# A change to a kernel

A Trainium2 kernel in Tile for eight cores. Each change is traced through the code before it is run; then its result is given, and at the end why.

## The inputs

From the reference program:

~~~python
kernel_name = 'mk_adj_ffn_d1_adj_r2_b35186'
~~~

The reference program's inputs, by name, type and shape, before any split over the cores:

~~~text
x: bfloat16 [10000, 128]
adj: bfloat16 [10000, 10000]
L0_gnn_item_feat: bfloat16 [10000, 128]
L0_gnn_W_item: bfloat16 [128, 128]
L0_gnn_b_item: bfloat16 [128]
L0_gnn_W_user: bfloat16 [128, 128]
L0_gnn_b_user: bfloat16 [128]
L0_ffn_Wg: bfloat16 [128, 8]
L0_ffn_bg: bfloat16 [8]
L0_ffn_bias: bfloat16 [8]
L0_ffn_W1: bfloat16 [8, 128, 256]
L0_ffn_b1: bfloat16 [8, 256]
L0_ffn_W2: bfloat16 [8, 256, 128]
L0_ffn_b2: bfloat16 [8, 128]
~~~

## The kernel

This version passes the check below.

~~~python
import concourse.tile as tile
from concourse import mybir, bass
from concourse.expressions import smin, smax
from concourse.masks import make_identity
BF = mybir.dt.bfloat16
F32 = mybir.dt.float32
U32 = mybir.dt.uint32
ACTF = mybir.ActivationFunctionType
ALU = mybir.AluOpType
R = 1264
PRE = 112
QW = 2496
GROUPS = [(0, 128), (112, 512), (624, 512), (1136, 128)]
CHUNKS = [[(0, 20), (20, 19)], [(0, 10), (10, 10), (20, 10), (30, 9)],
          [(0, 10), (10, 10), (20, 10), (30, 9)], [(0, 20), (20, 19)]]
TILE0 = [0, 1, 5, 9]
EPS = 1e-5
def input_shard_spec():
    return {}
def kernel(tc, ins, outs):
    nc = tc.nc
    adj, x, F = ins["adj"], ins["x"], ins["L0_gnn_item_feat"]
    out = outs[0]
    pid = nc.sync.partition_id()
    pid_a = nc.scalar.partition_id()
    row0 = nc.sync.snap(smax(pid * R - PRE, 0), min_val=0, max_val=7 * R - PRE)
    rowN = nc.sync.snap(pid * R, min_val=0, max_val=7 * R)
    f0 = nc.scalar.snap(smin(pid_a * 5, 34), min_val=0, max_val=34)
    from contextlib import ExitStack
    with ExitStack() as es:
        cpool = es.enter_context(tc.sbuf_pool(name="const", bufs=1))
        apool = es.enter_context(tc.sbuf_pool(name="adjp", bufs=3))
        tpool = es.enter_context(tc.sbuf_pool(name="tp", bufs=2))
        wpool = es.enter_context(tc.sbuf_pool(name="work", bufs=2))
        hpool = es.enter_context(tc.sbuf_pool(name="hid", bufs=4))
        ps_g = es.enter_context(tc.psum_pool(name="psg", bufs=2))
        ps_h = es.enter_context(tc.psum_pool(name="psh", bufs=2))
        ps_y = es.enter_context(tc.psum_pool(name="psy", bufs=2))
        ps_m = es.enter_context(tc.psum_pool(name="psm", bufs=2))
        def C(shape, dt, name):
            return cpool.tile(shape, dt, name=name)
        ident = C([128, 128], BF, "ident")
        make_identity(nc, ident[:])
        iota = C([128, 8], F32, "iota")
        for e in range(8):
            nc.gpsimd.memset(iota[:, e:e + 1], float(e))
        mhalf = C([128, 10], F32, "mhalf")
        nc.gpsimd.memset(mhalf[:], -0.5)
        fsh = C([128, 12, 128], BF, "fsh")
        nc.gpsimd.memset(fsh[:, 10:12, :], 0.0)
        w4 = C([128, 2, 128], BF, "w4")
        nc.scalar.dma_start(out=w4[:, 0, :], in_=ins["L0_gnn_W_item"][:, :])
        for a in range(4):
            src = F[bass.ds(f0 * 64 + a * QW, 320), :].rearrange("(j i t) d -> i j (t d)", j=5, t=2)
            nc.scalar.dma_start(out=fsh[32 * a:32 * a + 32, 0:10, :].rearrange("p (j t) d -> p j (t d)", t=2), in_=src)
        nc.scalar.dma_start(out=fsh[96:104, 10:12, :], in_=F[4 * QW:10000, :].rearrange("(i t) d -> i t d", t=2))
        bi = C([128, 128], BF, "bi")
        nc.gpsimd.dma_start(out=bi[:], in_=ins["L0_gnn_b_item"][None, :].broadcast_to([128, 128]))
        xt = C([128, 10, 128], BF, "xt")
        nc.sync.dma_start(out=xt[:, 0, :], in_=x[bass.ds(row0, 128), :])
        nc.sync.dma_start(out=xt[:, 1:10, :], in_=x[bass.ds(rowN, 1152), :].rearrange("(j p) d -> p j d", p=128))
        nc.gpsimd.dma_start(out=w4[:, 1, :], in_=ins["L0_gnn_W_user"][:, :])
        brow = C([17, 128], BF, "brow")
        nc.gpsimd.dma_start(out=brow[0:16, :], in_=ins["L0_ffn_b1"][:, :].rearrange("e (c p) -> (e c) p", c=2))
        nc.gpsimd.dma_start(out=brow[16:17, :], in_=ins["L0_gnn_b_user"][None, :])
        b2 = C([8, 128], BF, "b2")
        nc.gpsimd.dma_start(out=b2[:], in_=ins["L0_ffn_b2"][:, :])
        wg = C([128, 8], BF, "wg")
        nc.gpsimd.dma_start(out=wg[:], in_=ins["L0_ffn_Wg"][:, :])
        gb2 = C([128, 2, 8], BF, "gb2")
        nc.gpsimd.dma_start(out=gb2[:, 0, :], in_=ins["L0_ffn_bg"][None, :].broadcast_to([128, 8]))
        nc.gpsimd.dma_start(out=gb2[:, 1, :], in_=ins["L0_ffn_bias"][None, :].broadcast_to([128, 8]))
        gb = C([128, 8], F32, "gb")
        nc.gpsimd.tensor_add(out=gb[:], in0=gb2[:, 0, :], in1=gb2[:, 1, :])
        zt = C([128, 40, 64], BF, "zt")
        nc.gpsimd.memset(zt[:], 0.0)
        W1 = C([128, 8, 256], BF, "W1")
        W2 = C([128, 16, 128], BF, "W2")
        hall = C([128, 8, 1280], BF, "hall")
        recv = [C([128, 8, n], BF, f"recv{i}") for i, (_, n) in enumerate(GROUPS)]
        WT = C([128, 2, 128], BF, "WT")
        for i in range(2):
            p = ps_m.tile([128, 128], BF, name="tp_ps")
            nc.tensor.transpose(p[:], w4[:, i, :], ident[:])
            nc.scalar.copy(out=WT[:, i, :], in_=p[:])
        fT = C([128, 12, 128], BF, "fT")
        for k in range(3):
            p = ps_m.tile([128, 4, 128], BF, name="tp_ps")
            for q in range(4):
                nc.tensor.transpose(p[:, q, :], fsh[:, 4 * k + q, :], ident[:])
            nc.scalar.copy(out=fT[:, 4 * k:4 * k + 4, :], in_=p[:])
        hsh = C([128, 1280], BF, "hsh")
        h39 = C([128, 2, 128], BF, "h39")
        for k in range(3):
            p = ps_h.tile([128, 4, 128], F32, name="ph")
            for q in range(4):
                nc.tensor.matmul(p[:, q, :], lhsT=fT[:, 4 * k + q, :], rhs=WT[:, 0, :], start=True, stop=True)
            n = 4 if k < 2 else 2
            nc.vector.tensor_tensor(out=hsh[:, 512 * k:512 * k + 128 * n].rearrange("p (s d) -> p s d", d=128),
                                    in0=p[:, 0:n, :], in1=bi[:].unsqueeze(1).broadcast_to([128, n, 128]), op=ALU.add)
            if k == 2:
                nc.vector.tensor_tensor(out=h39[:], in0=p[:, 2:4, :],
                                        in1=bi[:].unsqueeze(1).broadcast_to([128, 2, 128]), op=ALU.add)
        with tc.collective(replica_groups=[list(range(8))], shared_outs=[hall[:]] + [r[:] for r in recv], sems=5) as cc:
            inc = cc.remote_dma_broadcast_einops(hall[:], hsh[:], remote_sem=cc.sems[0], repeat="R p f -> S p R f")
            cc.wait_inc(cc.sems[0], inc, acquire=[hall[:]])
            def hblk(b, t):
                s, j = (b // 5, b % 5) if b < 35 else (7, b - 34)
                return hall[:, s, (j * 2 + t) * 128:(j * 2 + t + 1) * 128]
            def layernorm(src, nt, tag):
                st = wpool.tile([128, nt, 6], F32, name=f"st{tag}")
                mv = wpool.tile([128, nt, 2], F32, name=f"mv{tag}")
                for j in range(nt):
                    nc.vector.bn_stats(out=st[:, j, :], in_=src(j))
                for j in range(nt):
                    nc.vector.bn_aggr(out=mv[:, j, :], in_=st[:, j, :])
                rs = wpool.tile([128, nt, 2], F32, name=f"rs{tag}")
                nc.gpsimd.tensor_scalar(out=mv[:, :, 1:2], in0=mv[:, :, 1:2], scalar1=EPS, scalar2=None, op0=ALU.add)
                nc.gpsimd.tensor_tensor(out=rs[:, :, 0:1], in0=mv[:, :, 1:2], in1=mhalf[:, 0:nt].unsqueeze(2), op=ALU.pow)
                nc.vector.scalar_tensor_tensor(out=rs[:, :, 1:2], in0=mv[:, :, 0:1], scalar=-1.0, in1=rs[:, :, 0:1], op0=ALU.mult, op1=ALU.mult)
                xn = wpool.tile([128, nt, 128], BF, name=f"xn{tag}")
                for j in range(nt):
                    nc.scalar.activation(out=xn[:, j, :], in_=src(j), func=ACTF.Identity, bias=rs[:, j, 1:2], scale=rs[:, j, 0:1])
                return xn
            def transpose_tiles(xn, nt, dst):
                for k in range(0, nt, 4):
                    m = min(4, nt - k)
                    p = ps_m.tile([128, m, 128], BF, name="tp_ps")
                    for q in range(m):
                        nc.tensor.transpose(p[:, q, :], xn[:, k + q, :], ident[:])
                    nc.scalar.copy(out=dst[:, k * 128:(k + m) * 128].rearrange("p (s d) -> p s d", d=128), in_=p[:])
            xnT = C([128, 1280], BF, "xnT")
            xn1 = layernorm(lambda j: xt[:, j, :], 10, "a")
            transpose_tiles(xn1, 10, xnT)
            b1T = C([128, 17], F32, "b1T")
            p = ps_m.tile([128, 17], BF, name="tp_ps")
            nc.tensor.transpose(p[:], brow[:], ident[0:17, 0:17])
            nc.scalar.copy(out=b1T[:], in_=p[:])
            TZ = C([128, 40, 64], BF, "TZ")
            def row(goff):
                return row0 if goff == 0 else rowN + (goff - PRE)
            for g, (goff, U) in enumerate(GROUPS):
                nt, nblk = U // 128, U // 32
                G = ps_g.tile([128, U], F32, name="G")
                nc.tensor.matmul(G[:], lhsT=WT[:, 1, :], rhs=xnT[:, TILE0[g] * 128:TILE0[g] * 128 + U], start=True, stop=False)
                for ci, (b0, nb) in enumerate(CHUNKS[g]):
                    at = apool.tile([128, nblk, nb * 64], BF, name="at")
                    for a in range(4):
                        c0 = a * QW + b0 * 64
                        nc.sync.dma_start(out=at[32 * a:32 * a + 32],
                                          in_=adj[bass.ds(row(goff), U), c0:c0 + nb * 64].rearrange("(n u) j -> u n j", u=32))
                    if g == 0 and ci == 0:
                        nc.sync.dma_start(out=zt[96:128, 0:4, 0:16],
                                          in_=adj[bass.ds(row0, 128), 4 * QW:10000].rearrange("(n u) j -> u n j", u=32))
                        nc.sync.dma_start(out=zt[96:128, 4:40, 0:16],
                                          in_=adj[bass.ds(rowN, 1152), 4 * QW:10000].rearrange("(n u) j -> u n j", u=32))
                        nc.scalar.dma_start(out=W1[:], in_=ins["L0_ffn_W1"][:, :, :].rearrange("e d h -> d e h"))
                        nc.scalar.dma_start(out=W2[:], in_=ins["L0_ffn_W2"][:, :, :].rearrange("e (c p) d -> p (e c) d", p=128))
                    T = tpool.tile([128, nblk, nb, 32, 2], BF, name="T")
                    half = (nb + 1) // 2
                    for s0, s1 in ((0, half), (half, nb)):
                        nc.vector.transpose(T[:, :, s0:s1].rearrange("p n b u t -> p n (b u t)").bitcast(U32),
                                            at[:, :, s0 * 64:s1 * 64].bitcast(U32))
                    for b in range(nb):
                        for t in range(2):
                            nc.tensor.matmul(G[:], lhsT=hblk(b0 + b, t), rhs=T[:, :, b, :, t], start=False, stop=False)
                    if g == 0 and ci == 0:
                        nc.vector.transpose(TZ[:].rearrange("p n j -> p (n j)").bitcast(U32),
                                            zt[:].rearrange("p n j -> p (n j)").bitcast(U32))
                TZv = TZ[:].rearrange("p n (u t) -> p n u t", t=2)
                for t in range(2):
                    nc.tensor.matmul(G[:], lhsT=h39[:, t, :], rhs=TZv[:, TILE0[g] * 4:TILE0[g] * 4 + nblk, :, t], start=False, stop=(t == 1))
                rT = wpool.tile([128, U], BF, name="rT")
                nc.scalar.activation(out=rT[:], in_=G[:], func=ACTF.Relu, bias=b1T[:, 16:17], scale=1.0)
                pr = ps_m.tile([128, nt, 128], BF, name="tp_ps")
                for j in range(nt):
                    nc.tensor.transpose(pr[:, j, :], rT[:, j * 128:(j + 1) * 128], ident[:])
                x1 = wpool.tile([128, nt, 128], F32, name="x1")
                nc.vector.tensor_tensor(out=x1[:], in0=xt[:, TILE0[g]:TILE0[g] + nt, :], in1=pr[:], op=ALU.add)
                xn2 = layernorm(lambda j: x1[:, j, :], nt, "b")
                xT2 = wpool.tile([128, U], BF, name="xT2")
                transpose_tiles(xn2, nt, xT2)
                pl = ps_m.tile([128, nt, 8], F32, name="tp_ps")
                for j in range(nt):
                    nc.tensor.matmul(pl[:, j, :], lhsT=xT2[:, j * 128:(j + 1) * 128], rhs=wg[:], start=True, stop=True)
                L = wpool.tile([128, nt, 8], F32, name="L")
                nc.vector.tensor_tensor(out=L[:], in0=pl[:], in1=gb[:].unsqueeze(1).broadcast_to([128, nt, 8]), op=ALU.add)
                M8 = wpool.tile([128, nt, 8], F32, name="M8")
                I8 = wpool.tile([128, nt, 8], U32, name="I8")
                for j in range(nt):
                    nc.vector.max(out=M8[:, j, :], in_=L[:, j, :])
                    nc.vector.max_index(out=I8[:, j, :], in_max=M8[:, j, :], in_values=L[:, j, :])
                IF = wpool.tile([128, nt, 2], F32, name="IF")
                nc.vector.tensor_copy(out=IF[:], in_=I8[:, :, 0:2])
                ws = wpool.tile([128, nt, 4], F32, name="ws")
                nc.vector.tensor_sub(out=ws[:, :, 0:1], in0=M8[:, :, 1:2], in1=M8[:, :, 0:1])
                nc.scalar.activation(out=ws[:, :, 3:4], in_=ws[:, :, 0:1], func=ACTF.Sigmoid)
                nc.vector.tensor_scalar(out=ws[:, :, 2:3], in0=ws[:, :, 3:4], scalar1=-1.0, scalar2=1.0, op0=ALU.mult, op1=ALU.add)
                cb = wpool.tile([128, 2, nt, 8], F32, name="cb")
                for q in range(2):
                    nc.vector.tensor_tensor(out=cb[:, q], in0=iota[:].unsqueeze(1).broadcast_to([128, nt, 8]),
                                            in1=IF[:, :, q:q + 1].broadcast_to([128, nt, 8]), op=ALU.is_equal)
                    nc.vector.tensor_tensor(out=cb[:, q], in0=cb[:, q], in1=ws[:, :, 2 + q:3 + q].broadcast_to([128, nt, 8]), op=ALU.mult)
                c = wpool.tile([128, nt, 8], F32, name="c")
                nc.vector.tensor_add(out=c[:], in0=cb[:, 0], in1=cb[:, 1])
                cbf = wpool.tile([128, nt, 8], BF, name="cbf")
                nc.vector.tensor_copy(out=cbf[:], in_=c[:])
                pc = ps_m.tile([8, U], BF, name="tp_ps")
                for j in range(nt):
                    nc.tensor.transpose(pc[:, j * 128:(j + 1) * 128], cbf[:, j, :], ident[:])
                cT = wpool.tile([8, U], BF, name="cT")
                nc.scalar.copy(out=cT[:], in_=pc[:])
                pb = ps_m.tile([128, nt, 128], F32, name="tp_ps")
                for j in range(nt):
                    nc.tensor.matmul(pb[:, j, :], lhsT=cT[:, j * 128:(j + 1) * 128], rhs=b2[:], start=True, stop=True)
                nc.vector.tensor_tensor(out=x1[:], in0=x1[:], in1=pb[:], op=ALU.add)
                o = wpool.tile([128, nt, 128], BF, name="o")
                for e in range(8):
                    hs = []
                    for k in range(2):
                        ph = ps_h.tile([128, U], F32, name="ph")
                        nc.tensor.matmul(ph[:], lhsT=W1[:, e, k * 128:(k + 1) * 128], rhs=xT2[:], start=True, stop=True)
                        h = hpool.tile([128, U], BF, name="h")
                        nc.scalar.activation(out=h[:], in_=ph[:], func=ACTF.Relu, bias=b1T[:, 2 * e + k:2 * e + k + 1], scale=1.0)
                        hs.append(h)
                    py = ps_y.tile([128, nt, 128], F32, name="py")
                    for j in range(nt):
                        for k in range(2):
                            nc.tensor.matmul(py[:, j, :], lhsT=hs[k][:, j * 128:(j + 1) * 128], rhs=W2[:, 2 * e + k, :], start=(k == 0), stop=(k == 1))
                    for j in range(nt):
                        nc.vector.scalar_tensor_tensor(out=(o if e == 7 else x1)[:, j, :], in0=py[:, j, :], scalar=c[:, j, e:e + 1],
                                                       in1=x1[:, j, :], op0=ALU.mult, op1=ALU.add)
                inc = cc.remote_dma_broadcast_einops(recv[g][:], o[:].rearrange("p j d -> p (j d)"), remote_sem=cc.sems[1 + g], repeat="R p f -> S p R f")
                cc.wait_inc(cc.sems[1 + g], inc, acquire=[recv[g][:]])
                for r in range(8):
                    if g == 0:
                        if r == 0:
                            continue
                        nc.sync.dma_start(out=out[r * R - PRE:r * R, :], in_=recv[g][0:112, r, :])
                    else:
                        lo = r * R - PRE + goff
                        nc.sync.dma_start(out=out[lo:lo + U, :].rearrange("(j p) d -> p j d", p=128),
                                          in_=recv[g][:, r, :].rearrange("p (j d) -> p j d", d=128))
~~~

## The check

Each version is built for the chip and then run in the instruction-level simulator with its race detector on. The run must end, and the outputs must be finite and agree with the reference within bounds. A version can fail by a data race, a semaphore race, a deadlock, NaN or inf, wrong values, a read of memory that it has not written, or a refusal by the build. The simulator fills memory that was never written with NaN and refuses most reads of bytes that still belong to an earlier tile. Tile gives a tile its slot at its first write; tiles of one tag take their slots in the order in which the code first writes them, while other ready work may be reordered; a deadlock over slots is found when the kernel is built.

## Change 1, to the kernel above

~~~diff
--- before.py
+++ after.py
@@ -1,243 +1,353 @@
+from contextlib import ExitStack
 import concourse.tile as tile
-from concourse import mybir, bass
-from concourse.expressions import smin, smax
-from concourse.masks import make_identity
+from concourse import bass, mybir
+from concourse.expressions import smax
+from concourse.libnrt import CoreAddress, get_dma_mask_from_physical, logical_to_physical_core_id
 BF = mybir.dt.bfloat16
 F32 = mybir.dt.float32
 U32 = mybir.dt.uint32
 ACTF = mybir.ActivationFunctionType
 ALU = mybir.AluOpType
+POOL = mybir.EngineType.Pool
 R = 1264
 PRE = 112
 QW = 2496
-GROUPS = [(0, 128), (112, 512), (624, 512), (1136, 128)]
-CHUNKS = [[(0, 20), (20, 19)], [(0, 10), (10, 10), (20, 10), (30, 9)],
-          [(0, 10), (10, 10), (20, 10), (30, 9)], [(0, 20), (20, 19)]]
-TILE0 = [0, 1, 5, 9]
+Q3 = 8720
+N = 10000
 EPS = 1e-5
+GROUPS = [[0, 1], [2, 3], [4, 5], [6, 7], [8, 9]]
+UNITS = [(0, 10), (10, 10), (20, 10), (30, 10)]
 def input_shard_spec():
     return {}
 def kernel(tc, ins, outs):
+    import numpy as np
     nc = tc.nc
     adj, x, F = ins["adj"], ins["x"], ins["L0_gnn_item_feat"]
     out = outs[0]
     pid = nc.sync.partition_id()
-    pid_a = nc.scalar.partition_id()
-    row0 = nc.sync.snap(smax(pid * R - PRE, 0), min_val=0, max_val=7 * R - PRE)
     rowN = nc.sync.snap(pid * R, min_val=0, max_val=7 * R)
-    f0 = nc.scalar.snap(smin(pid_a * 5, 34), min_val=0, max_val=34)
-    from contextlib import ExitStack
+    rowP = nc.sync.snap(smax(pid * R - PRE, 0), min_val=0, max_val=7 * R - PRE)
     with ExitStack() as es:
         cpool = es.enter_context(tc.sbuf_pool(name="const", bufs=1))
-        apool = es.enter_context(tc.sbuf_pool(name="adjp", bufs=3))
-        tpool = es.enter_context(tc.sbuf_pool(name="tp", bufs=2))
+        apool = es.enter_context(tc.sbuf_pool(name="adjp", bufs=6))
+        tpool = es.enter_context(tc.sbuf_pool(name="tp", bufs=6))
         wpool = es.enter_context(tc.sbuf_pool(name="work", bufs=2))
-        hpool = es.enter_context(tc.sbuf_pool(name="hid", bufs=4))
         ps_g = es.enter_context(tc.psum_pool(name="psg", bufs=2))
         ps_h = es.enter_context(tc.psum_pool(name="psh", bufs=2))
         ps_y = es.enter_context(tc.psum_pool(name="psy", bufs=2))
         ps_m = es.enter_context(tc.psum_pool(name="psm", bufs=2))
         def C(shape, dt, name):
             return cpool.tile(shape, dt, name=name)
+        id_d = nc.inline_tensor(np.eye(128, dtype=mybir.dt.np(BF)), name="ident_d")
+        io_d = nc.inline_tensor(np.tile(np.arange(8, dtype=np.float32), (128, 1)), name="iota_d")
         ident = C([128, 128], BF, "ident")
-        make_identity(nc, ident[:])
         iota = C([128, 8], F32, "iota")
-        for e in range(8):
-            nc.gpsimd.memset(iota[:, e:e + 1], float(e))
+        xt = C([128, 10, 128], BF, "xt")
+        w2 = C([128, 2, 128], BF, "w2")
+        ft = C([128, 40, 260], BF, "ft")
+        bi = C([128, 128], BF, "bi")
+        bu = C([1, 128], BF, "bu")
+        ones = C([1, 128], BF, "ones")
+        zer = C([1, 130], BF, "zer")
+        brow = C([16, 128], BF, "brow")
+        b2 = C([8, 128], BF, "b2")
+        wg = C([128, 8], BF, "wg")
+        gb2 = C([128, 2, 8], BF, "gb2")
+        gb = C([128, 8], F32, "gb")
+        W1 = C([128, 8, 256], BF, "W1")
+        W2 = C([128, 16, 128], BF, "W2")
         mhalf = C([128, 10], F32, "mhalf")
         nc.gpsimd.memset(mhalf[:], -0.5)
-        fsh = C([128, 12, 128], BF, "fsh")
-        nc.gpsimd.memset(fsh[:, 10:12, :], 0.0)
-        w4 = C([128, 2, 128], BF, "w4")
-        nc.scalar.dma_start(out=w4[:, 0, :], in_=ins["L0_gnn_W_item"][:, :])
-        for a in range(4):
-            src = F[bass.ds(f0 * 64 + a * QW, 320), :].rearrange("(j i t) d -> i j (t d)", j=5, t=2)
-            nc.scalar.dma_start(out=fsh[32 * a:32 * a + 32, 0:10, :].rearrange("p (j t) d -> p j (t d)", t=2), in_=src)
-        nc.scalar.dma_start(out=fsh[96:104, 10:12, :], in_=F[4 * QW:10000, :].rearrange("(i t) d -> i t d", t=2))
-        bi = C([128, 128], BF, "bi")
+        nc.vector.memset(ft[:, :, 0:2], 1.0)
+        nc.vector.memset(ft[:, :, 258:260], 1.0)
+        nc.vector.memset(ones[:], 1.0)
+        nc.vector.memset(zer[:], 0.0)
+        recv = [C([128, 7, len(g) * 128], BF, f"recv{i}") for i, g in enumerate(GROUPS)]
+        def urows(t):
+            if t < 8:
+                return (rowN + (t // 2) * 256 + t % 2, 2, 128)
+            return (rowN + 1024, 1, 128) if t == 8 else (rowP, 1, PRE)
+        nc.scalar.dma_start(out=ident[:], in_=id_d[:, :])
+        nc.scalar.dma_start(out=w2[:, 0, :], in_=ins["L0_gnn_W_item"][:, :])
+        nc.scalar.dma_start(out=w2[:, 1, :], in_=ins["L0_gnn_W_user"][:, :])
+        def load_f(q):
+            b0, nb = UNITS[q]
+            for a in range(4):
+                n = 9 if (q == 3 and a < 3) else nb
+                c0 = a * QW + b0 * 64 if (a < 3 or b0 < 20) else Q3 + (b0 - 20) * 64
+                nc.scalar.dma_start(out=ft[32 * a:32 * a + 32, b0:b0 + n, 2:258],
+                                    in_=F[c0:c0 + n * 64, :].rearrange("(b i t) d -> i b (t d)", i=32, t=2))
+            if b0 == 20:
+                nc.gpsimd.memset(ft[96:120, 20, :], 0.0)
+        chunks = {}
+        def load_chunk(t, c):
+            at = apool.tile([128, 4, 1280], BF, name="at")
+            r0, step, cnt = urows(t)
+            for a in range(4):
+                n = 1216 if (c == 1 and a < 3) else 1280
+                c0 = a * QW + c * 1280 if (a < 3 or c == 0) else Q3
+                if t < 9:
+                    src = adj[bass.ds(r0, 128, step=step) if step > 1 else bass.ds(r0, 128), c0:c0 + n]
+                    nc.sync.dma_start(out=at[32 * a:32 * a + 32, :, 0:n], in_=src.rearrange("(n u) j -> u n j", u=32))
+                else:
+                    src = adj[bass.ds(r0, 96), c0:c0 + n]
+                    nc.sync.dma_start(out=at[32 * a:32 * a + 32, 0:3, 0:n], in_=src.rearrange("(n u) j -> u n j", u=32))
+                    nc.sync.dma_start(out=at[32 * a:32 * a + 16, 3, 0:n], in_=adj[bass.ds(r0 + 96, 16), c0:c0 + n])
+            chunks[t, c] = at
+        load_f(0)
+        for k in range(4):
+            nc.sync.dma_start(out=xt[:, 2 * k:2 * k + 2, :], in_=x[bass.ds(rowN + 256 * k, 256), :].rearrange("(p j) d -> p j d", j=2))
+        load_chunk(0, 0)
+        load_f(1)
+        nc.sync.dma_start(out=xt[:, 8, :], in_=x[bass.ds(rowN + 1024, 128), :])
+        nc.vector.memset(xt[96:128, 9, :], 0.0)
+        nc.sync.dma_start(out=xt[0:PRE, 9, :], in_=x[bass.ds(rowP, PRE), :])
+        load_chunk(0, 1)
+        load_f(2)
+        load_f(3)
         nc.gpsimd.dma_start(out=bi[:], in_=ins["L0_gnn_b_item"][None, :].broadcast_to([128, 128]))
-        xt = C([128, 10, 128], BF, "xt")
-        nc.sync.dma_start(out=xt[:, 0, :], in_=x[bass.ds(row0, 128), :])
-        nc.sync.dma_start(out=xt[:, 1:10, :], in_=x[bass.ds(rowN, 1152), :].rearrange("(j p) d -> p j d", p=128))
-        nc.gpsimd.dma_start(out=w4[:, 1, :], in_=ins["L0_gnn_W_user"][:, :])
-        brow = C([17, 128], BF, "brow")
-        nc.gpsimd.dma_start(out=brow[0:16, :], in_=ins["L0_ffn_b1"][:, :].rearrange("e (c p) -> (e c) p", c=2))
-        nc.gpsimd.dma_start(out=brow[16:17, :], in_=ins["L0_gnn_b_user"][None, :])
-        b2 = C([8, 128], BF, "b2")
-        nc.gpsimd.dma_start(out=b2[:], in_=ins["L0_ffn_b2"][:, :])
-        wg = C([128, 8], BF, "wg")
+        nc.gpsimd.dma_start(out=bu[:], in_=ins["L0_gnn_b_user"][None, :])
         nc.gpsimd.dma_start(out=wg[:], in_=ins["L0_ffn_Wg"][:, :])
-        gb2 = C([128, 2, 8], BF, "gb2")
         nc.gpsimd.dma_start(out=gb2[:, 0, :], in_=ins["L0_ffn_bg"][None, :].broadcast_to([128, 8]))
         nc.gpsimd.dma_start(out=gb2[:, 1, :], in_=ins["L0_ffn_bias"][None, :].broadcast_to([128, 8]))
-        gb = C([128, 8], F32, "gb")
-        nc.gpsimd.tensor_add(out=gb[:], in0=gb2[:, 0, :], in1=gb2[:, 1, :])
-        zt = C([128, 40, 64], BF, "zt")
-        nc.gpsimd.memset(zt[:], 0.0)
-        W1 = C([128, 8, 256], BF, "W1")
-        W2 = C([128, 16, 128], BF, "W2")
-        hall = C([128, 8, 1280], BF, "hall")
-        recv = [C([128, 8, n], BF, f"recv{i}") for i, (_, n) in enumerate(GROUPS)]
+        nc.gpsimd.dma_start(out=iota[:], in_=io_d[:, :])
+        nc.gpsimd.dma_start(out=brow[:], in_=ins["L0_ffn_b1"][:, :].rearrange("e (c p) -> (e c) p", c=2))
+        nc.gpsimd.dma_start(out=b2[:], in_=ins["L0_ffn_b2"][:, :])
         WT = C([128, 2, 128], BF, "WT")
+        p = ps_m.tile([128, 2, 128], BF, name="m_ps")
         for i in range(2):
-            p = ps_m.tile([128, 128], BF, name="tp_ps")
-            nc.tensor.transpose(p[:], w4[:, i, :], ident[:])
-            nc.scalar.copy(out=WT[:, i, :], in_=p[:])
-        fT = C([128, 12, 128], BF, "fT")
-        for k in range(3):
-            p = ps_m.tile([128, 4, 128], BF, name="tp_ps")
-            for q in range(4):
-                nc.tensor.transpose(p[:, q, :], fsh[:, 4 * k + q, :], ident[:])
-            nc.scalar.copy(out=fT[:, 4 * k:4 * k + 4, :], in_=p[:])
-        hsh = C([128, 1280], BF, "hsh")
-        h39 = C([128, 2, 128], BF, "h39")
-        for k in range(3):
-            p = ps_h.tile([128, 4, 128], F32, name="ph")
-            for q in range(4):
-                nc.tensor.matmul(p[:, q, :], lhsT=fT[:, 4 * k + q, :], rhs=WT[:, 0, :], start=True, stop=True)
-            n = 4 if k < 2 else 2
-            nc.vector.tensor_tensor(out=hsh[:, 512 * k:512 * k + 128 * n].rearrange("p (s d) -> p s d", d=128),
-                                    in0=p[:, 0:n, :], in1=bi[:].unsqueeze(1).broadcast_to([128, n, 128]), op=ALU.add)
-            if k == 2:
-                nc.vector.tensor_tensor(out=h39[:], in0=p[:, 2:4, :],
-                                        in1=bi[:].unsqueeze(1).broadcast_to([128, 2, 128]), op=ALU.add)
-        with tc.collective(replica_groups=[list(range(8))], shared_outs=[hall[:]] + [r[:] for r in recv], sems=5) as cc:
-            inc = cc.remote_dma_broadcast_einops(hall[:], hsh[:], remote_sem=cc.sems[0], repeat="R p f -> S p R f")
-            cc.wait_inc(cc.sems[0], inc, acquire=[hall[:]])
-            def hblk(b, t):
-                s, j = (b // 5, b % 5) if b < 35 else (7, b - 34)
-                return hall[:, s, (j * 2 + t) * 128:(j * 2 + t + 1) * 128]
-            def layernorm(src, nt, tag):
-                st = wpool.tile([128, nt, 6], F32, name=f"st{tag}")
-                mv = wpool.tile([128, nt, 2], F32, name=f"mv{tag}")
-                for j in range(nt):
-                    nc.vector.bn_stats(out=st[:, j, :], in_=src(j))
-                for j in range(nt):
-                    nc.vector.bn_aggr(out=mv[:, j, :], in_=st[:, j, :])
-                rs = wpool.tile([128, nt, 2], F32, name=f"rs{tag}")
-                nc.gpsimd.tensor_scalar(out=mv[:, :, 1:2], in0=mv[:, :, 1:2], scalar1=EPS, scalar2=None, op0=ALU.add)
-                nc.gpsimd.tensor_tensor(out=rs[:, :, 0:1], in0=mv[:, :, 1:2], in1=mhalf[:, 0:nt].unsqueeze(2), op=ALU.pow)
-                nc.vector.scalar_tensor_tensor(out=rs[:, :, 1:2], in0=mv[:, :, 0:1], scalar=-1.0, in1=rs[:, :, 0:1], op0=ALU.mult, op1=ALU.mult)
-                xn = wpool.tile([128, nt, 128], BF, name=f"xn{tag}")
-                for j in range(nt):
-                    nc.scalar.activation(out=xn[:, j, :], in_=src(j), func=ACTF.Identity, bias=rs[:, j, 1:2], scale=rs[:, j, 0:1])
-                return xn
-            def transpose_tiles(xn, nt, dst):
-                for k in range(0, nt, 4):
-                    m = min(4, nt - k)
-                    p = ps_m.tile([128, m, 128], BF, name="tp_ps")
-                    for q in range(m):
-                        nc.tensor.transpose(p[:, q, :], xn[:, k + q, :], ident[:])
-                    nc.scalar.copy(out=dst[:, k * 128:(k + m) * 128].rearrange("p (s d) -> p s d", d=128), in_=p[:])
-            xnT = C([128, 1280], BF, "xnT")
-            xn1 = layernorm(lambda j: xt[:, j, :], 10, "a")
-            transpose_tiles(xn1, 10, xnT)
-            b1T = C([128, 17], F32, "b1T")
-            p = ps_m.tile([128, 17], BF, name="tp_ps")
-            nc.tensor.transpose(p[:], brow[:], ident[0:17, 0:17])
-            nc.scalar.copy(out=b1T[:], in_=p[:])
-            TZ = C([128, 40, 64], BF, "TZ")
-            def row(goff):
-                return row0 if goff == 0 else rowN + (goff - PRE)
-            for g, (goff, U) in enumerate(GROUPS):
-                nt, nblk = U // 128, U // 32
-                G = ps_g.tile([128, U], F32, name="G")
-                nc.tensor.matmul(G[:], lhsT=WT[:, 1, :], rhs=xnT[:, TILE0[g] * 128:TILE0[g] * 128 + U], start=True, stop=False)
-                for ci, (b0, nb) in enumerate(CHUNKS[g]):
-                    at = apool.tile([128, nblk, nb * 64], BF, name="at")
-                    for a in range(4):
-                        c0 = a * QW + b0 * 64
-                        nc.sync.dma_start(out=at[32 * a:32 * a + 32],
-                                          in_=adj[bass.ds(row(goff), U), c0:c0 + nb * 64].rearrange("(n u) j -> u n j", u=32))
-                    if g == 0 and ci == 0:
-                        nc.sync.dma_start(out=zt[96:128, 0:4, 0:16],
-                                          in_=adj[bass.ds(row0, 128), 4 * QW:10000].rearrange("(n u) j -> u n j", u=32))
-                        nc.sync.dma_start(out=zt[96:128, 4:40, 0:16],
-                                          in_=adj[bass.ds(rowN, 1152), 4 * QW:10000].rearrange("(n u) j -> u n j", u=32))
-                        nc.scalar.dma_start(out=W1[:], in_=ins["L0_ffn_W1"][:, :, :].rearrange("e d h -> d e h"))
-                        nc.scalar.dma_start(out=W2[:], in_=ins["L0_ffn_W2"][:, :, :].rearrange("e (c p) d -> p (e c) d", p=128))
-                    T = tpool.tile([128, nblk, nb, 32, 2], BF, name="T")
-                    half = (nb + 1) // 2
-                    for s0, s1 in ((0, half), (half, nb)):
-                        nc.vector.transpose(T[:, :, s0:s1].rearrange("p n b u t -> p n (b u t)").bitcast(U32),
-                                            at[:, :, s0 * 64:s1 * 64].bitcast(U32))
-                    for b in range(nb):
-                        for t in range(2):
-                            nc.tensor.matmul(G[:], lhsT=hblk(b0 + b, t), rhs=T[:, :, b, :, t], start=False, stop=False)
-                    if g == 0 and ci == 0:
-                        nc.vector.transpose(TZ[:].rearrange("p n j -> p (n j)").bitcast(U32),
-                                            zt[:].rearrange("p n j -> p (n j)").bitcast(U32))
-                TZv = TZ[:].rearrange("p n (u t) -> p n u t", t=2)
-                for t in range(2):
-                    nc.tensor.matmul(G[:], lhsT=h39[:, t, :], rhs=TZv[:, TILE0[g] * 4:TILE0[g] * 4 + nblk, :, t], start=False, stop=(t == 1))
-                rT = wpool.tile([128, U], BF, name="rT")
-                nc.scalar.activation(out=rT[:], in_=G[:], func=ACTF.Relu, bias=b1T[:, 16:17], scale=1.0)
-                pr = ps_m.tile([128, nt, 128], BF, name="tp_ps")
-                for j in range(nt):
-                    nc.tensor.transpose(pr[:, j, :], rT[:, j * 128:(j + 1) * 128], ident[:])
-                x1 = wpool.tile([128, nt, 128], F32, name="x1")
-                nc.vector.tensor_tensor(out=x1[:], in0=xt[:, TILE0[g]:TILE0[g] + nt, :], in1=pr[:], op=ALU.add)
-                xn2 = layernorm(lambda j: x1[:, j, :], nt, "b")
-                xT2 = wpool.tile([128, U], BF, name="xT2")
-                transpose_tiles(xn2, nt, xT2)
-                pl = ps_m.tile([128, nt, 8], F32, name="tp_ps")
-                for j in range(nt):
-                    nc.tensor.matmul(pl[:, j, :], lhsT=xT2[:, j * 128:(j + 1) * 128], rhs=wg[:], start=True, stop=True)
-                L = wpool.tile([128, nt, 8], F32, name="L")
-                nc.vector.tensor_tensor(out=L[:], in0=pl[:], in1=gb[:].unsqueeze(1).broadcast_to([128, nt, 8]), op=ALU.add)
-                M8 = wpool.tile([128, nt, 8], F32, name="M8")
-                I8 = wpool.tile([128, nt, 8], U32, name="I8")
-                for j in range(nt):
-                    nc.vector.max(out=M8[:, j, :], in_=L[:, j, :])
-                    nc.vector.max_index(out=I8[:, j, :], in_max=M8[:, j, :], in_values=L[:, j, :])
-                IF = wpool.tile([128, nt, 2], F32, name="IF")
+            nc.tensor.transpose(p[:, i, :], w2[:, i, :], ident[:])
+        nc.scalar.copy(out=WT[:], in_=p[:])
+        b1T = C([128, 16], F32, "b1T")
+        xnT = C([128, 10, 128], BF, "xnT")
+        def norm_stats(src, js, tag):
+            nt = len(js)
+            st = wpool.tile([128, nt, 6], F32, name=f"st{tag}")
+            mv = wpool.tile([128, nt, 2], F32, name=f"mv{tag}")
+            for i, j in enumerate(js):
+                nc.vector.bn_stats(out=st[:, i, :], in_=src(j))
+            for i in range(nt):
+                nc.vector.bn_aggr(out=mv[:, i, :], in_=st[:, i, :])
+            rs = wpool.tile([128, nt, 2], F32, name=f"rs{tag}")
+            nc.gpsimd.tensor_scalar(out=mv[:, :, 1:2], in0=mv[:, :, 1:2], scalar1=EPS, scalar2=None, op0=ALU.add)
+            nc.gpsimd.tensor_tensor(out=rs[:, :, 0:1], in0=mv[:, :, 1:2], in1=mhalf[:, 0:nt].unsqueeze(2), op=ALU.pow)
+            nc.vector.scalar_tensor_tensor(out=rs[:, :, 1:2], in0=mv[:, :, 0:1], scalar=-1.0, in1=rs[:, :, 0:1], op0=ALU.mult, op1=ALU.mult)
+            return rs
+        def normalise(src, js, rs, tag):
+            xn = wpool.tile([128, len(js), 128], BF, name=f"xn{tag}")
+            for i, j in enumerate(js):
+                nc.scalar.activation(out=xn[:, i, :], in_=src(j), func=ACTF.Identity, bias=rs[:, i, 1:2], scale=rs[:, i, 0:1])
+            return xn
+        def transpose_tiles(xn, n, dst):
+            p = ps_m.tile([128, n, 128], BF, name="m_ps")
+            for q in range(n):
+                nc.tensor.transpose(p[:, q, :], xn[:, q, :], ident[:])
+            nc.scalar.copy(out=dst, in_=p[:])
+        def ln1_stages():
+            st = []
+            for js in ([0, 1, 2, 3], [4, 5, 6, 7], [8, 9]):
+                d = {}
+                def a(js=js, d=d):
+                    d["rs"] = norm_stats(lambda j: xt[:, j, :], js, "a")
+                    d["xn"] = normalise(lambda j: xt[:, j, :], js, d["rs"], "a")
+                def b(js=js, d=d):
+                    transpose_tiles(d["xn"], len(js), xnT[:, js[0]:js[-1] + 1, :])
+                st += [a, b]
+            def c():
+                p = ps_m.tile([128, 16], BF, name="m_ps")
+                nc.tensor.transpose(p[:], brow[:], ident[0:16, 0:16])
+                nc.scalar.copy(out=b1T[:], in_=p[:])
+                nc.vector.tensor_add(out=gb[:], in0=gb2[:, 0, :], in1=gb2[:, 1, :])
+            return st + [c]
+        cc = es.enter_context(tc.collective(replica_groups=[list(range(8))], shared_outs=[r[:] for r in recv], sems=5))
+        Ts = {}
+        def transposes(t, q):
+            at = chunks[t, q // 2]
+            T = tpool.tile([128, 10, 4, 64], BF, name="T")
+            s = (q % 2) * 640
+            nb = 9 if q == 3 else 10
+            nc.vector.transpose(T[:, 0:nb].rearrange("p b n u -> p n b u").bitcast(U32),
+                                at[:, :, s:s + nb * 64].rearrange("p n (b u) -> p n b u", u=64).bitcast(U32))
+            if q == 3:
+                nc.vector.transpose(T[96:128, 9].bitcast(U32), at[96:128, :, 1216:1280].bitcast(U32))
+            Ts[t, q] = T
+        Gs = {}
+        def matmuls(t, q):
+            T = Ts[t, q]
+            if q == 0:
+                Gs[t] = ps_g.tile([128, 130], F32, name="G")
+                nc.tensor.matmul(Gs[t][:], lhsT=zer[:, 0:128], rhs=zer[:], start=True, stop=False)
+            G = Gs[t]
+            for b in range(10):
+                p0 = 96 if (q == 3 and b == 9) else 0
+                v = T[p0:128, b].rearrange("p n (u t) -> p (n u) t", t=2)
+                last = q == 3 and b == 9
+                nc.tensor.matmul(G[:, 0:129], lhsT=v[:, :, 0], rhs=ft[p0:128, 10 * q + b, 1:130], start=False, stop=False)
+                nc.tensor.matmul(G[:, 1:130], lhsT=v[:, :, 1], rhs=ft[p0:128, 10 * q + b, 130:259], start=False, stop=last)
+        gsum = {}
+        def drain(t):
+            gt = wpool.tile([128, 128], BF, name=f"gt{t % 2}")
+            nc.scalar.copy(out=gt[:], in_=Gs[t][:, 1:129])
+            s = wpool.tile([128, 2], F32, name=f"s{t % 2}")
+            nc.vector.tensor_copy(out=s[:], in_=Gs[t][:, 0:130:129])
+            nc.gpsimd.tensor_add(out=s[:, 0:1], in0=s[:, 0:1], in1=s[:, 1:2])
+            gsum[t] = (gt, s)
+        def post_stages(g, final):
+            js = GROUPS[g]
+            nt = len(js)
+            U = nt * 128
+            d = {}
+            W = wpool.tile
+            def p1():
+                p = ps_m.tile([128, nt, 128], BF, name="m_ps")
+                for i, t in enumerate(js):
+                    nc.tensor.transpose(p[:, i, :], gsum[t][0][:], ident[:])
+                d["gT"] = W([128, nt, 128], BF, name="gT")
+                nc.scalar.copy(out=d["gT"][:], in_=p[:])
+            def p2():
+                p = ps_m.tile([128, nt, 128], F32, name="m_ps")
+                z = W([128, nt, 128], F32, name="z")
+                d["x1"] = W([128, nt, 128], F32, name="x1")
+                for i, t in enumerate(js):
+                    nc.tensor.matmul(p[:, i, :], lhsT=xnT[:, t, :], rhs=WT[:, 1, :], start=True, stop=False)
+                    nc.tensor.matmul(p[:, i, :], lhsT=ones[:], rhs=bu[:], start=False, stop=False)
+                    nc.tensor.matmul(p[:, i, :], lhsT=d["gT"][:, i, :], rhs=WT[:, 0, :], start=False, stop=True)
+                for i, t in enumerate(js):
+                    nc.vector.scalar_tensor_tensor(out=z[:, i, :], in0=bi[:], scalar=gsum[t][1][:, 0:1], in1=p[:, i, :], op0=ALU.mult, op1=ALU.add)
+                nc.vector.scalar_tensor_tensor(out=d["x1"][:], in0=z[:], scalar=0.0, in1=xt[:, js[0]:js[-1] + 1, :], op0=ALU.max, op1=ALU.add)
+            def p3():
+                src = lambda i: d["x1"][:, i, :]
+                rs = norm_stats(src, list(range(nt)), "b")
+                d["xn2"] = normalise(src, list(range(nt)), rs, "b")
+            def p4():
+                d["xT2"] = W([128, nt, 128], BF, name="xT2")
+                transpose_tiles(d["xn2"], nt, d["xT2"][:])
+            def p5():
+                p = ps_m.tile([128, nt, 8], F32, name="m_ps")
+                for i in range(nt):
+                    nc.tensor.matmul(p[:, i, :], lhsT=d["xT2"][:, i, :], rhs=wg[:], start=True, stop=True)
+                L = W([128, nt, 8], F32, name="L")
+                nc.vector.tensor_tensor(out=L[:], in0=p[:], in1=gb[:].unsqueeze(1).broadcast_to([128, nt, 8]), op=ALU.add)
+                M8 = d["M8"] = W([128, nt, 8], F32, name="M8")
+                I8 = d["I8"] = W([128, nt, 8], U32, name="I8")
+                for i in range(nt):
+                    nc.vector.max(out=M8[:, i, :], in_=L[:, i, :])
+                    nc.vector.max_index(out=I8[:, i, :], in_max=M8[:, i, :], in_values=L[:, i, :])
+            def p6():
+                M8, I8 = d["M8"], d["I8"]
+                ev = nc.vector if final else nc.gpsimd
+                ws = W([128, nt, 4], F32, name="ws")
+                ev.tensor_sub(out=ws[:, :, 0:1], in0=M8[:, :, 1:2], in1=M8[:, :, 0:1])
+                nc.scalar.activation(out=ws[:, :, 3:4], in_=ws[:, :, 0:1], func=ACTF.Sigmoid)
+                nc.scalar.activation(out=ws[:, :, 2:3], in_=ws[:, :, 0:1], func=ACTF.Sigmoid, scale=-1.0)
+                IF = W([128, nt, 2], F32, name="IF")
                 nc.vector.tensor_copy(out=IF[:], in_=I8[:, :, 0:2])
-                ws = wpool.tile([128, nt, 4], F32, name="ws")
-                nc.vector.tensor_sub(out=ws[:, :, 0:1], in0=M8[:, :, 1:2], in1=M8[:, :, 0:1])
-                nc.scalar.activation(out=ws[:, :, 3:4], in_=ws[:, :, 0:1], func=ACTF.Sigmoid)
-                nc.vector.tensor_scalar(out=ws[:, :, 2:3], in0=ws[:, :, 3:4], scalar1=-1.0, scalar2=1.0, op0=ALU.mult, op1=ALU.add)
-                cb = wpool.tile([128, 2, nt, 8], F32, name="cb")
-                for q in range(2):
-                    nc.vector.tensor_tensor(out=cb[:, q], in0=iota[:].unsqueeze(1).broadcast_to([128, nt, 8]),
-                                            in1=IF[:, :, q:q + 1].broadcast_to([128, nt, 8]), op=ALU.is_equal)
-                    nc.vector.tensor_tensor(out=cb[:, q], in0=cb[:, q], in1=ws[:, :, 2 + q:3 + q].broadcast_to([128, nt, 8]), op=ALU.mult)
-                c = wpool.tile([128, nt, 8], F32, name="c")
-                nc.vector.tensor_add(out=c[:], in0=cb[:, 0], in1=cb[:, 1])
-                cbf = wpool.tile([128, nt, 8], BF, name="cbf")
-                nc.vector.tensor_copy(out=cbf[:], in_=c[:])
-                pc = ps_m.tile([8, U], BF, name="tp_ps")
-                for j in range(nt):
-                    nc.tensor.transpose(pc[:, j * 128:(j + 1) * 128], cbf[:, j, :], ident[:])
-                cT = wpool.tile([8, U], BF, name="cT")
-                nc.scalar.copy(out=cT[:], in_=pc[:])
-                pb = ps_m.tile([128, nt, 128], F32, name="tp_ps")
-                for j in range(nt):
-                    nc.tensor.matmul(pb[:, j, :], lhsT=cT[:, j * 128:(j + 1) * 128], rhs=b2[:], start=True, stop=True)
-                nc.vector.tensor_tensor(out=x1[:], in0=x1[:], in1=pb[:], op=ALU.add)
-                o = wpool.tile([128, nt, 128], BF, name="o")
-                for e in range(8):
-                    hs = []
-                    for k in range(2):
-                        ph = ps_h.tile([128, U], F32, name="ph")
-                        nc.tensor.matmul(ph[:], lhsT=W1[:, e, k * 128:(k + 1) * 128], rhs=xT2[:], start=True, stop=True)
-                        h = hpool.tile([128, U], BF, name="h")
-                        nc.scalar.activation(out=h[:], in_=ph[:], func=ACTF.Relu, bias=b1T[:, 2 * e + k:2 * e + k + 1], scale=1.0)
-                        hs.append(h)
-                    py = ps_y.tile([128, nt, 128], F32, name="py")
-                    for j in range(nt):
+                cb = W([128, 2, nt, 8], F32, name="cb")
+                nc.vector.tensor_tensor(out=cb[:], in0=iota[:].unsqueeze(1).unsqueeze(1).broadcast_to([128, 2, nt, 8]),
+                                        in1=IF[:].rearrange("p n q -> p q n").unsqueeze(3).broadcast_to([128, 2, nt, 8]), op=ALU.is_equal)
+                ev.tensor_tensor(out=cb[:], in0=cb[:], in1=ws[:, :, 2:4].rearrange("p n q -> p q n").unsqueeze(3).broadcast_to([128, 2, nt, 8]), op=ALU.mult)
+                c = d["c"] = W([128, nt, 8], F32, name="c")
+                ev.tensor_add(out=c[:], in0=cb[:, 0], in1=cb[:, 1])
+                d["cbf"] = W([128, nt, 8], BF, name="cbf")
+                ev.tensor_copy(out=d["cbf"][:], in_=c[:])
+            def p7():
+                p = ps_m.tile([8, nt, 128], BF, name="m_ps")
+                for i in range(nt):
+                    nc.tensor.transpose(p[:, i, :], d["cbf"][:, i, :], ident[:])
+                d["cT"] = W([8, nt, 128], BF, name="cT")
+                nc.scalar.copy(out=d["cT"][:], in_=p[:])
+            def p8():
+                p = ps_m.tile([128, nt, 128], F32, name="m_ps")
+                for i in range(nt):
+                    nc.tensor.matmul(p[:, i, :], lhsT=d["cT"][:, i, :], rhs=b2[:], start=True, stop=True)
+                nc.vector.tensor_tensor(out=d["x1"][:], in0=d["x1"][:], in1=p[:], op=ALU.add)
+                if not final:
+                    d["ys"] = W([128, 8, nt, 128], BF, name="ys")
+                d["o"] = W([128, nt, 128], BF, name="o")
+            def ex(e):
+                def run():
+                    if e < 8:
+                        ph = ps_h.tile([128, 2, U], F32, name="ph")
+                        h = W([128, 2, U], BF, name="h")
                         for k in range(2):
-                            nc.tensor.matmul(py[:, j, :], lhsT=hs[k][:, j * 128:(j + 1) * 128], rhs=W2[:, 2 * e + k, :], start=(k == 0), stop=(k == 1))
-                    for j in range(nt):
-                        nc.vector.scalar_tensor_tensor(out=(o if e == 7 else x1)[:, j, :], in0=py[:, j, :], scalar=c[:, j, e:e + 1],
-                                                       in1=x1[:, j, :], op0=ALU.mult, op1=ALU.add)
-                inc = cc.remote_dma_broadcast_einops(recv[g][:], o[:].rearrange("p j d -> p (j d)"), remote_sem=cc.sems[1 + g], repeat="R p f -> S p R f")
-                cc.wait_inc(cc.sems[1 + g], inc, acquire=[recv[g][:]])
-                for r in range(8):
-                    if g == 0:
-                        if r == 0:
-                            continue
-                        nc.sync.dma_start(out=out[r * R - PRE:r * R, :], in_=recv[g][0:112, r, :])
+                            nc.tensor.matmul(ph[:, k, :], lhsT=W1[:, e, 128 * k:128 * k + 128], rhs=d["xT2"][:].rearrange("p j u -> p (j u)"), start=True, stop=True)
+                        for k in range(2):
+                            nc.scalar.activation(out=h[:, k, :], in_=ph[:, k, :], func=ACTF.Relu, bias=b1T[:, 2 * e + k:2 * e + k + 1], scale=1.0)
+                        d["h", e] = h
+                    if e > 0:
+                        f = e - 1
+                        h = d["h", f]
+                        py = ps_y.tile([128, nt, 128], F32, name="py")
+                        for i in range(nt):
+                            for k in range(2):
+                                nc.tensor.matmul(py[:, i, :], lhsT=h[:, k, 128 * i:128 * i + 128], rhs=W2[:, 2 * f + k, :], start=(k == 0), stop=(k == 1))
+                        for i in range(nt):
+                            c = d["c"][:, i, f:f + 1]
+                            if final:
+                                nc.vector.scalar_tensor_tensor(out=(d["o"] if f == 7 else d["x1"])[:, i, :], in0=py[:, i, :], scalar=c,
+                                                               in1=d["x1"][:, i, :], op0=ALU.mult, op1=ALU.add)
+                            else:
+                                nc.scalar.activation(out=d["ys"][:, f, i, :], in_=py[:, i, :], func=ACTF.Copy, scale=c)
+                return run
+            def fin():
+                if not final:
+                    ys = d["ys"]
+                    for w in (4, 2, 1):
+                        nc.gpsimd.tensor_add(out=ys[:, 0:w], in0=ys[:, 0:w], in1=ys[:, w:2 * w])
+                    nc.gpsimd.tensor_add(out=d["o"][:], in0=d["x1"][:], in1=ys[:, 0])
+            def send():
+                o = d["o"]
+                for arm in tc.SwitchCoreId([POOL], n=128):
+                    r = arm.logical % 8
+                    home = arm.logical - r
+                    tgt = logical_to_physical_core_id(home, arm.node_id_4)
+                    if r:
+                        peer = CoreAddress.from_physical(tgt)
+                        mask = get_dma_mask_from_physical(arm.pa.phys, tgt)
+                        cc.remote_dma(recv[g][:, r - 1, :], o[:].rearrange("p j d -> p (j d)"), remote_sem=cc.sems[g],
+                                      pid=peer.pnc, routing_id=peer.rid, dma_engine_mask=mask)
                     else:
-                        lo = r * R - PRE + goff
-                        nc.sync.dma_start(out=out[lo:lo + U, :].rearrange("(j p) d -> p j d", p=128),
-                                          in_=recv[g][:, r, :].rearrange("p (j d) -> p j d", d=128))
+                        if g == 0:
+                            cc.wait_entry_barrier(synchronizes=[recv[0][:]])
+                        total = 0
+                        for s in range(1, 8):
+                            sp = logical_to_physical_core_id(home + s, arm.node_id_4)
+                            total += bin(get_dma_mask_from_physical(sp, tgt)).count("1")
+                        cc.wait_inc(cc.sems[g], total, acquire=[recv[g][:]])
+                        for s in range(8):
+                            src = o if s == 0 else recv[g][:, s - 1, :].rearrange("p (j d) -> p j d", d=128)
+                            b = s * R
+                            if g < 4:
+                                nc.gpsimd.dma_start(out=out[b + 256 * g:b + 256 * g + 256, :].rearrange("(p j) d -> p j d", j=2), in_=src)
+                            else:
+                                nc.gpsimd.dma_start(out=out[b + 1024:b + 1152, :], in_=src[:, 0, :])
+                                if s:
+                                    nc.gpsimd.dma_start(out=out[b - PRE:b, :], in_=src[0:PRE, 1, :])
+            return [p1, p2, p3, p4, p5, p6, p7, p8] + [ex(e) for e in range(9)] + [fin, send]
+        units = [(t, q) for g in GROUPS for t in g for q in range(4)]
+        pending = ln1_stages()
+        left = 4
+        transposes(*units[0])
+        loads = [(t, c) for g in GROUPS for t in g for c in range(2)][2:]
+        for u, (t, q) in enumerate(units):
+            if u % 2 == 0 and loads:
+                load_chunk(*loads.pop(0))
+            if u == 4:
+                nc.scalar.dma_start(out=W1[:], in_=ins["L0_ffn_W1"][:, :, :].rearrange("e d h -> d e h"))
+                nc.scalar.dma_start(out=W2[:], in_=ins["L0_ffn_W2"][:, :, :].rearrange("e (c p) d -> p (e c) d", p=128))
+            if u + 1 < len(units):
+                transposes(*units[u + 1])
+            matmuls(t, q)
+            n = -(-len(pending) // left) if left > 0 else len(pending)
+            for _ in range(n):
+                pending.pop(0)()
+            left -= 1
+            if q == 3:
+                drain(t)
+                g = next(i for i, js in enumerate(GROUPS) if t in js)
+                if t == GROUPS[g][-1]:
+                    assert not pending
+                    pending = post_stages(g, g == len(GROUPS) - 1)
+                    left = 7
+        for s in pending:
+            s()
~~~

### Trace

1. Hunks in order.
   - Imports and constants: new `POOL`, `Q3 = 8720`, ten 128-row tiles in five `GROUPS`, four column `UNITS`; `make_identity` becomes inline tensors.
   - Pools: `adjp` bufs 3 to 6, `tp` 2 to 6, `hid` gone.
   - Const tiles: `ft` [128,40,260] replaces `fsh`, `hsh`, `h39` and `hall`; new `ones`, `zer`, `bu`; `recv` is [128,7,256] times five.
   - Loads: `load_f`, `load_chunk` (tag `at` [128,4,1280]), `urows`; `xt` by row pairs.
   - Adjacency product: `T` [128,10,4,64], `G` [128,130] F32, `drain` to `gt` and `s`.
   - Post stages: tag `m_ps`, then `ph`, `py`, `ys`, `o`.
   - Send: each core sends to core 0 of its group of eight, which waits on `cc.sems[g]` and writes `out` from the Pool queue.
   - Driver: 40 units, transposes one unit ahead, post stages spread over seven units.

2. Feature layout. In `load_f`, a<3 covers blocks 0..38, and 39*64 = 2496 = `QW`. For a=3, blocks 0..19 cover 7488..8767; blocks 20..39 start at 8720 and end at 8720+1280 = 10000. Rows 8720..8767 appear twice: 48 rows, 24 pairs, partitions 96..119 of block 20. `nc.gpsimd.memset(ft[96:120, 20, :], 0.0)` zeroes exactly those, ones columns included. Block 39 of partitions 0..95 has no features. Is it read? `p0 = 96 if (q == 3 and b == 9) else 0` limits both operands to 96..127. Closed.

3. Accumulation algebra. Columns 1..129 of `ft` hold 1.0 and then the even feature; 130..258 hold the odd feature and then 1.0. The first matmul adds an even row-sum to G column 0 and features to 1..128; the second adds features to 1..128 and an odd row-sum to 129. `s[:, 0:1] + s[:, 1:2]` is the full row-sum, multiplied by `bi` in p2. This equals adj@(F W^T + b).

4. PSUM bits for G. Two overlapping ranges accumulate with `start=False`. Does anything set the bits first? The `zer` matmul with `start=True` writes columns 0..129 over all 128 partitions, so later adds land on zero. Per the Trainium skill's PSUM page, `first_mm` clears the bank's bits over the written quadrants. G has its own bank, so no other group is touched. The K=32 matmuls at partition 96 use a legal row position; a different row tile must not write the same bank simultaneously; their immediate predecessors span the full array and overlap the same rows, but the opening `zer` matmul has K=1 at partition 0. Likely no collision.

5. PSUM space and groups. Four pools of two banks make eight. `ph` [128,2,256] F32 is 2048 bytes, exactly one bank. In p2 tile i=0 finishes three matmuls before i=1 starts, so a bank-wide clear costs nothing. `py` closes each i before the next.

6. SBUF. `at`: 6*10240 = 61440 bytes. `T`: 6*5120 = 30720. `ft` 20800, `recv` 5*3584 = 17920, `W1` and `W2` 8192; work tiles are a few tens of KiB. The total is well below 208 KiB.

7. `load_chunk` for t<9. Partitions 32a..32a+31 receive four n-blocks. In chunk 1, a<3 loads 1216 columns. Does a transpose read 1216..1279 there? q=2 reads 0..639; q=3 reads 640..640+576 = 1216 on all partitions, then `at[96:128, :, 1216:1280]`, where a=3 loaded 1280 columns. All written. Tile 8 starts at rowN+1024 with 128 contiguous rows. Closed for t=0..8.

8. `load_chunk` for t=9. `urows(9)` gives (rowP, 1, 112). The writes are `at[32 * a:32 * a + 32, 0:3, 0:n]` for 96 rows and `at[32 * a:32 * a + 16, 3, 0:n]` for 16 rows. Partitions 32a+16..32a+31 at n=3 therefore receive nothing: 16..31, 48..63, 80..95 and 112..127. Is there a memset of `at`? The only one related to the short tile is `nc.vector.memset(xt[96:128, 9, :], 0.0)`, which touches `xt`. No line fills the rest of `at`.

9. Is that gap read? `transposes(9, 0)` does `nc.vector.transpose(T[:, 0:nb]..., at[:, :, s:s + nb * 64]...)`, with all 128 partitions and all four n. It reads partition 16, n=3, columns 0..639, which this tile did not write. `cnt` is unpacked and never used to narrow the read. The same holds for q=1, 2, 3.

10. What lies in those bytes? Chunks are loaded in the order (0,0), (0,1), (1,0) and so on; (9,0) is the nineteenth `at` tile, (9,1) the twentieth, with six slots. The slot of (9,0) previously held the thirteenth tile, (6,0), fully written. The bytes belong to that earlier tile, and the check refuses such a read. Were the slot fresh, they would be NaN instead. Output rows 112..127 of tile 9 are discarded by `src[0:PRE, 1, :]`, but that does not excuse the read.

11. Slots and hang. `T` has one tile ahead with six slots; `at` is released after two units. `h` has two slots and expert e reads h of e-1 before e+1 overwrites. `gt0` and `gt1` have two slots each and are consumed in p1 before reuse two groups later. No cycle found.

12. Send. Nonzero cores write `recv[g][:, r - 1, :]`, a distinct slice per sender, on a distinct semaphore per group. The home sums the masks of the seven senders and acquires `recv[g]` before the output DMAs. Output rows: 256g..256g+255, then 1024..1151, then b-112..b-1; 1152+112 = 1264, disjoint. The entry barrier is waited on by name in the home arm only; how `remote_dma` treats it on a sender is not printed.

13. Small operands. Pool work in p6 and `fin` uses only SBUF. `ones`, `zer` and `bu` are written before use. `xt[:, 9]` is zeroed at 96..127 before the 112-row load, so layernorm reads written bytes. By contrast tile 9's `at` has no such fill.

14. Weighing. Algebra, banks, space and indices close. The one certain fault is the unwritten quarter-block corner in tile 9's `at`, read by `nc.vector.transpose` on every core and schedule, from a recycled slot. The forecast is a refused read of another tile's bytes; the sender-side barrier stays an unprinted, lesser risk.

Verdict before the run: it reads memory that it has not written, or goes out of bounds (chance of passing: 10 in 100).

### Result

The version read memory that it had not written, or went out of bounds.

~~~text
concourse.bass_interp.WorkerFailure: Worker process crashed during simulation: 2 (exit code 1), 3 (exit code 1), 4 (exit code 1), 5 (exit code 1), 6 (exit code 1), 7 (exit code 1), 8 (exit code 1)
Worker 2 raised RuntimeError: Attempt to read data for sbuf tensor at_2446 (id: 191) accessed memory that's potentially conflicting with
- at_1373 (line 84, id: 136)
(The other workers' errors are in this exception's `raised`, and on stderr.)
~~~

## Trying a fix

Steps 8 to 10 found it. at_2446 (id 191) is likely tile (9,0) and at_1373 (id 136) tile (6,0), six `at` tiles earlier; recounting SBUF tiles between them gives 55, the id difference. The repair must write partitions 32a+16 to 32a+31 of block 3.

~~~diff
--- before.py
+++ after.py
@@ -84,4 +84,6 @@
             at = apool.tile([128, 4, 1280], BF, name="at")
             r0, step, cnt = urows(t)
+            if t == 9:
+                nc.vector.memset(at[:, 3, :], 0.0)
             for a in range(4):
                 n = 1216 if (c == 1 and a < 3) else 1280
~~~

The memset starts at partition 0 and precedes the 16-row loads, which Tile orders after it, so both chunks of tile 9 are written wherever `nc.vector.transpose` reads. The padding rows become finite zeros and are never stored. No space is added, and the slot order of `at` stays. The risk is hidden behind the crash: the final group, the home arm's counts and output, and the senders' entry barrier, which only the home arm names for group 0. Chance of passing: 66 in 100.

The patched version passed the check.

The pass confirms that the unwritten rows of block 3 were the fault the check refused, and that nothing behind it failed, the senders' entry barrier included; the patched version was not run on a chip. The memset cures: the bytes become defined before the transposes read them, though it changes no stored row, since the padding rows were dropped already. That the ids count only SBUF tiles is inferred.

## Why change 1 failed

For most reads, every byte that an instruction reads must have been written through the tile that it reads, even where the result is dropped later; the rule comes from the check, which refuses most reads of bytes still belonging to an earlier tile. Before the change the first group loaded a full 128 rows through `row0`, so each block was whole.

On a chip only the checker seems to object (not run): the stale adjacency values are finite, each affects only its own user row, 112 to 127, and `src[0:PRE, 1, :]` discards those rows.

The trace in hindsight. Steps 8 to 10 decided it and hold. The message shows only that an earlier `at` tile held the bytes; that it was (6, 0) rests on round-robin reuse and on a recount of the ids that fits it. Step 14's "on every core" follows from the code; the message lists workers 2 to 8 only and does not settle the other. The sender-side barrier doubt of step 12 stands unchanged in the patched version, so it did not fail the check.

To carry over. When a change adds a short last tile to a recycled tag, compare the partitions and blocks its narrower loads write with what the full-width reader takes; for most reads, rows dropped at the output still have to be written before they are read.
